# A change to a kernel

A Trainium2 kernel in raw Bass. Each change is traced through the code before it is run; then its result is given, and at the end why.

## The inputs

From the reference program:

~~~python
kernel_name = 'mk_seq_preln_d1_jaxref_r4_848234'
_drawn_inputs = setup_inputs
def setup_inputs(seed: int=0):
    np.random.seed(seed)
    _w = jnp.asarray
    def _L0_attn_setup():
        import jax, jax.numpy as jnp
        import numpy as np
        N_EMBD = 256
        N_HEAD = 16
        HEAD_DIM = N_EMBD // N_HEAD
        LATENT_DIM = N_EMBD // 2
        B, T = (4, 512)
        key = jax.random.key(seed)
        ks = jax.random.split(key, 5)
        def init(k, fan_in, fan_out):
            bound = 1.0 / np.sqrt(fan_in)
            return jax.random.uniform(k, (fan_in, fan_out), jnp.float32, -bound, bound)
        return {'x': jax.random.normal(ks[0], (B, T, N_EMBD), jnp.float32), 'Wc_down': init(ks[1], N_EMBD, LATENT_DIM), 'Wq_up': init(ks[2], LATENT_DIM, N_EMBD), 'Wkv_up': init(ks[3], LATENT_DIM, 2 * HEAD_DIM), 'Wc_proj': init(ks[4], N_EMBD, N_EMBD)}
    _L0_attn_in = _L0_attn_setup()
    def _L0_ffn_setup():
        import jax, jax.numpy as jnp
        import numpy as np
        B, S, N_EMBD = (4, 1024, 256)
        HIDDEN = 4 * N_EMBD
        M_BITS_FC = 3
        M_BITS_PROJ = 3
        BLOCK_K = 32
        def block_quant(v, m_bits, bk):
            *lead, K = v.shape
            vb = v.reshape(*lead, K // bk, bk)
            amax = jnp.max(jnp.abs(vb), axis=-1, keepdims=True)
            tiny = jnp.asarray(2.0 ** (-126), v.dtype)
            e = jnp.floor(jnp.log2(jnp.maximum(amax, tiny)))
            scale = jnp.exp2(e - m_bits)
            q = jnp.round(vb / scale) * scale
            q = vb + jax.lax.stop_gradient(q - vb)
            return q.reshape(v.shape)
        def lowprec_linear(x, w, b, m_bits, bk):
            xq = block_quant(x, m_bits, bk)
            wq = block_quant(w, m_bits, bk)
            return jnp.einsum('bsk,nk->bsn', xq, wq) + b
        key = jax.random.key(seed)
        k0, k1, k2 = jax.random.split(key, 3)
        x = jax.random.normal(k0, (B, S, N_EMBD), jnp.float32)
        w_fc = jax.random.normal(k1, (HIDDEN, N_EMBD), jnp.float32) * (1.0 / np.sqrt(N_EMBD))
        b_fc = jnp.zeros((HIDDEN,), jnp.float32)
        w_proj = jax.random.normal(k2, (N_EMBD, HIDDEN), jnp.float32) * (1.0 / np.sqrt(HIDDEN))
        b_proj = jnp.zeros((N_EMBD,), jnp.float32)
        return {'x': x, 'w_fc': w_fc, 'b_fc': b_fc, 'w_proj': w_proj, 'b_proj': b_proj}
    _L0_ffn_in = _L0_ffn_setup()
    _d = {'L0_attn_x': _L0_attn_in['x'], 'L0_attn_Wc_down': _L0_attn_in['Wc_down'], 'L0_attn_Wq_up': _L0_attn_in['Wq_up'], 'L0_attn_Wkv_up': _L0_attn_in['Wkv_up'], 'L0_attn_Wc_proj': _L0_attn_in['Wc_proj'], 'L0_ffn_w_fc': _L0_ffn_in['w_fc'], 'L0_ffn_b_fc': _L0_ffn_in['b_fc'], 'L0_ffn_w_proj': _L0_ffn_in['w_proj'], 'L0_ffn_b_proj': _L0_ffn_in['b_proj']}
    _x0 = _d['L0_attn_x']
    _d['L0_attn_x'] = jax.random.normal(jax.random.fold_in(jax.random.key(seed), 1), (8, 1024, 256), dtype=_x0.dtype)
    del _x0
    return _d
def setup_inputs(seed=0):
    import zlib
    import numpy as np
    out = dict(_drawn_inputs(seed))
    spreads = {'L0_ffn_b_fc': (0.0, 0.1), 'L0_ffn_b_proj': (0.0, 0.1)}
    factors = {}
    for name, (base, spread) in spreads.items():
        noise = np.random.default_rng([zlib.crc32(name.encode()), seed]).standard_normal(out[name].shape)
        drawn = base * np.exp(spread * noise) if base else spread * noise
        out[name] = jnp.asarray(drawn.astype(out[name].dtype))
    for name, factor in factors.items():
        out[name] = (out[name] * factor).astype(out[name].dtype)
    return out
~~~

## The kernel

This version passes the check below. Parts that the changes do not touch are left out, as marked.

~~~python
from contextlib import ExitStack
import concourse.bass as bass
from concourse import mybir
F32 = mybir.dt.float32
BF16 = mybir.dt.bfloat16
I32 = mybir.dt.int32
ALU = mybir.AluOpType
ACT = mybir.ActivationFunctionType
AX = mybir.AxisListType
P = 128
B, T, C = 8, 1024, 256
H, D = 16, 16
F = 1024
NT = T // P
CHUNK = 512
NCH = T // CHUNK
KC = C // P
KF = F // P
BLK = 32
MBITS = 3
GROUP = 4
NG = H // GROUP
SCALE = 1.0 / float(D) ** 0.5
EPS = 1e-5
SAFE_SCORE = 80.0
SAFE_PRODUCT = 0.95 * SAFE_SCORE / (D * SCALE)
PAIRS = [(0, 0), (0, 1), (1, 0), (0, 2), (1, 1), (2, 0)]
# ... lines 28 to 33 stand in the diff
P_SLOTS = 5
FREE = 1
LAG = 3
def attention_tiles():
    tiles, units = [], []
    for g in range(NG):
        for c in range(NCH):
            for kb in range((c + 1) * CHUNK // P):
                q0 = max(kb * P, c * CHUNK)
# ... lines 43 to 47 left out
                units.append(dict(g=g, c=c, kb=kb, first=kb == 0, last=kb == (c + 1) * CHUNK // P - 1,
                                  tiles=[n for n, t in enumerate(tiles) if t["unit"] == len(units)]))
    return tiles, units
TILES, UNITS = attention_tiles()
NTILE, NUNIT = len(TILES), len(UNITS)
DIAGS = [n for n, t in enumerate(TILES) if t["diag"]]
NYACC = NG * NCH
PV_AT = [u["tiles"][-1] + LAG for u in UNITS]
# ... lines 56 to 73 stand in the diff
def at(table, slot):
    return [k for k, v in table.items() if v == slot]
def wait(eng, sem, value):
    if isinstance(value, int) and value <= 0:
        return
    eng.wait_ge(sem, value)
def hold(eng, sem, tick, value):
    wait(eng, sem, value)
    eng.sem_inc(tick, 1)
def block_kernel(nc, x, wc_down, wq_up, wkv_up, wc_proj, w_fc, b_fc, w_proj, b_proj, out):
    ctx = ExitStack()
    with ctx:
        def sb(name, shape, dt):
            return ctx.enter_context(nc.sbuf_tensor(name, shape, dt))
        def psum(name, shape, dt=F32):
            return ctx.enter_context(nc.psum_tensor(name, shape, dt))
        def sem(name):
            return ctx.enter_context(nc.semaphore(name))
        ident_f = sb("ident_f", [P, P], F32)
# ... lines 93 to 99 stand in the diff
        wq = sb("wq", [P, H * D], F32)
        wkv = sb("wkv", [P, 2 * D], F32)
        wc = sb("wc", [P, KC, C], F32)
        w_fc_t = sb("w_fc_t", [P, KC, F], BF16)
        w_proj_t = sb("w_proj_t", [P, KF, C], BF16)
        xa = sb("xa", [P, NT, C], F32)
        stats = sb("stats", [P, NT, 6], F32)
        mv = sb("mv", [P, NT, 2], F32)
        rstd = sb("rstd", [P, NT], F32)
        xn_t = sb("xn_t", [P, KC, CHUNK], F32)
        lat_t = sb("lat_t", [P, CHUNK], F32)
        qs = sb("qs", [P, KC, 3, T], BF16)
        q_rest = sb("q_rest", [P, KC, CHUNK], F32)
        ks = sb("ks", [D, 3, T], BF16)
# ... lines 114 to 129 stand in the diff
        rstd2 = sb("rstd2", [P, NT], F32)
        xn2 = sb("xn2", [P, NT, C], F32)
        xq = sb("xq", [P, NT, C], BF16)
        xq_t = sb("xq_t", [P, KC, T], BF16)
        x_exp = sb("x_exp", [P, 2, T // BLK], F32)
        h = sb("h", [P, NT, F], F32)
        hq = sb("hq", [P, 2, F], BF16)
# ... lines 137 to 145 left out
        pj = psum("pj", [P, CHUNK])
        fd = psum("fd", [P, CHUNK])
        fd_b = fd[:, :].bitcast(BF16)
        score_b = [score[:, s, :].bitcast(BF16) for s in range(2)]
        w_in = sem("w_in"); ffw_in = sem("ffw_in"); bias_in = sem("bias_in"); bias3_in = sem("bias3_in")
        pool_const = sem("pool_const"); const_ready = sem("const_ready"); ones_ready = sem("ones_ready")
# ... lines 152 to 162 stand in the diff
        ffn1_mm = sem("ffn1_mm"); gelu_done = sem("gelu_done"); hq_done = sem("hq_done"); out_done = sem("out_done")
        rm_mm = sem("rm_mm"); rm_read = sem("rm_read"); rm_max = sem("rm_max"); rm_split = sem("rm_split")
        rm_tr = sem("rm_tr"); rm_rows = sem("rm_rows"); rm_in = sem("rm_in")
# ... lines 166 to 182 stand in the diff
            return exps.unsqueeze(2).broadcast_to([P, exps.shape[1], BLK])
        def p_view(t, slot):
            n = len(t["heads"])
            return probs[:, slot, 0:n * t["step"]].rearrange("p (n w) -> p n w", n=n)[:, :, 0:t["w"]]
# ... lines 187 to 190 left out
        def run(eng, step):
# ... lines 192 to 196 left out
            step(B, False, False, True)
        @block.sync
        def _(sp):
            sp.sem_inc(out_done, FREE)
            sp.dma_start(xa[:, :, :], x_v[0]).then_inc(x_in, 16)
            sp.dma_start(wd[:, :, :], wc_down.rearrange("(k p) n -> p k n", p=P)).then_inc(w_in, 16)
# ... lines 203 to 239 stand in the diff
                    flag = sp.value_load(safe[0:1, 0:1], min_val=0, max_val=1)
                    with sp.If(flag > 0):
                        sp.sem_inc(rm_in, RM_IN)
# ... lines 243 to 280 stand in the diff
            gp = nc.gpsimd
            gp.memset(ident_f[:, :], 0.0).then_inc(pool_const, 1)
            gp.memset(ident_b[:, :], 0.0).then_inc(pool_const, 1)
            gp.memset(future[:, :], 0.0).then_inc(pool_const, 1)
            gp.memset(ones3[:, :], 0.0).then_inc(pool_const, 1)
            gp.memset(neg_half[:, :], -0.5)
# ... lines 287 to 289 left out
            gp.memset(bias3[:, :], 0.0).then_inc(pool_const, 1)
# ... lines 291 to 296 left out
            gp.memset(ones3[0:3, :], 1.0).then_inc(const_ready, 1)
            def mask(b, n):
                t = TILES[n]
                hold(pool, exp_done, pool_tick, b * NTILE + n + 1)
                v = p_view(t, n % P_SLOTS)[:, :, 0:P]
                gp.affine_select(out=v, in_=v, compare_op=ALU.is_ge, fill=0.0, base=0,
                                 pattern=[[0, len(t["heads"])], [1, P]], channel_multiplier=-1).then_inc(mask_done, 1)
            def inverse_deviation(mv_, rstd_, mv_sem, rstd_sem, c):
                hold(pool, mv_sem, pool_tick, c * NT + NT)
# ... lines 306 to 355 stand in the diff
            run(pool, step)
        @block.scalar
        def _(act):
            def exp_tile(b, n, slot):
                t = TILES[n]
                wait(act, s_mm, b * NTILE + n + 1)
                before = n - P_SLOTS
                unit = TILES[before]["unit"] - NUNIT * (before < 0)
                wait(act, pv_done, b * NUNIT + unit + 1)
                nc.scalar.activation(p_view(t, n % P_SLOTS), score_view(t, slot), ACT.Exp, scale=SCALE).then_inc(exp_done, 1)
            def gelu_tile(a, j, slot):
# ... lines 367 to 373 stand in the diff
                        exp_tile(b, n, pos % 2)
                    else:
                        gelu_tile(b - 1, n, pos % 2)
            run(act, step)
        @block.vector
        def _(dve):
            v = nc.vector
            def exponents(exps, src, done, count):
                v.tensor_reduce(exps, src, AX.X, ALU.max, apply_absolute_value=True).then_inc(done, 1)
                wait(dve, done, count + 1)
                bits = exps.bitcast(I32)
                v.tensor_scalar(bits, bits, EXP_MASK, HALF_BIT, op0=ALU.bitwise_and, op1=ALU.bitwise_or).then_inc(done, 1)
                wait(dve, done, count + 2)
                v.scalar_tensor_tensor(src, bcast(exps), ROUND, src, op0=ALU.mult, op1=ALU.add).then_inc(done, 1)
            def quantise(dst, exps, src, done, count):
                exponents(exps, src, done, count)
                wait(dve, done, count + 3)
                v.scalar_tensor_tensor(dst, bcast(exps), -ROUND, src, op0=ALU.mult, op1=ALU.add).then_inc(done, 1)
            def blocks(ap):
                return ap.rearrange("p (n k) -> p n k", k=BLK)
# ... lines 394 to 413 stand in the diff
                        unit = b * NRM + qb * H + hh
                        dve.wait_ge(rm_max, unit + FREE)
                        dve.wait_ge(rm_mm, unit + 1)
                        if qb:
# ... lines 418 to 426 left out
                v.tensor_tensor(nm_rest[:, :, :], neg_max[:, :, :], nm_parts[:, :, 0, :], op=ALU.subtract).then_inc(rm_split, 1)
# ... lines 428 to 430 left out
                v.tensor_tensor(nm_rest[:, :, :], nm_rest[:, :, :], nm_parts[:, :, 1, :], op=ALU.subtract).then_inc(rm_split, 1)
# ... lines 432 to 434 left out
                v.tensor_copy(nm_t[:, :], score_b[1][0:3 * H, 0:T]).then_inc(rm_rows, 1)
            def no_row_maxima(b):
                dve.sem_inc(rm_read, NRM)
# ... lines 438 to 447 stand in the diff
                if kind == "T":
                    v.tensor_copy(xn_t[:, piece[2], :], pj[:, :]).then_inc(pj_read, 1)
                elif kind == "LAT":
# ... lines 451 to 466 stand in the diff
                                  pj[:, 0:4 * D].rearrange("p (j d) -> p j d", d=D)).then_inc(pj_read, 1)
                else:
                    v.tensor_reduce(bound[0:1, 0:2], pj[0:1, 0:2 * P].rearrange("a (n p) -> a n p", n=2), AX.X,
                                    ALU.max).then_inc(pj_read, 1)
                    wait(dve, pj_read, c * N_PROJECT + N_PROJECT)
                    v.tensor_tensor(bound[0:1, 2:3], bound[0:1, 0:1], bound[0:1, 1:2], op=ALU.mult).then_inc(flag_done, 1)
                    wait(dve, flag_done, 3 * c + 1)
                    v.tensor_scalar(bound[0:1, 3:4], bound[0:1, 2:3], SAFE_PRODUCT, None, op0=ALU.is_le).then_inc(flag_done, 1)
                    wait(dve, flag_done, 3 * c + 2)
                    v.tensor_copy(safe[0:1, 0:1], bound[0:1, 3:4]).then_inc(flag_done, 1)
            def feed_piece(a, piece):
                wait(dve, fd_mm, a * N_FEED + FEED.index(piece) + 1)
                kind, n = piece
# ... lines 480 to 497 left out
            def quantise_x(a, u):
                wait(dve, xn2_done, a * NT + 4 * u + 4)
                half = slice(4 * u, 4 * u + 4)
                quantise(blocks(xq[:, half, :].rearrange("p j c -> p (j c)")), x_exp[:, u, :],
                         blocks(xn2[:, half, :].rearrange("p j c -> p (j c)")), xq_done, a * 8 + 4 * u)
            def quantise_h(a, j):
                wait(dve, gelu_done, a * NT + j + 1)
                if j >= 2:
                    wait(dve, fd_mm, a * N_FEED + FEED.index(("HT", j - 2)) + 1)
                quantise(blocks(hq[:, j % 2, :]), h_exp[:, j % 2, :], blocks(h[:, j, :]), hq_done, (a * NT + j) * 4 + FREE)
            def copy_y(b, n):
# ... lines 509 to 520 stand in the diff
                    v.bn_stats(stats[:, j, :], xa[:, j, :]).then_inc(ln1_stats, 1)
                if i == NT // 2 - 1:
                    hold(dve, ln1_stats, dve_tick, c * NT + NT)
# ... lines 524 to 533 stand in the diff
                    wait(dve, s_mm, b * NTILE)
                    v.tensor_copy(k_rows[0:MAXROW, :], k_next[:, :]).then_inc(k_ready, 1)
                    hold(dve, flag_done, dve_tick, 3 * b + 3)
# ... lines 537 to 541 left out
                for s in range(NTILE):
                    if attend and s == LAG:
                        wait(dve, pv_done, b * NUNIT)
                        wait(dve, pj_read, (b + 1) * N_PROJECT)
                        v.tensor_copy(v_ones[:, :, 0:D], v_next[:, :, :]).then_inc(v_ready, 1)
                    if project:
                        for piece in at(PROJECT_AT, s):
# ... lines 549 to 559 stand in the diff
                            quantise_h(b - 1, QUANT_H_AT.index(s))
                    for n, u in enumerate(UNITS):
                        if attend and u["last"] and PV_AT[n] == s:
                            copy_y(b, n)
                        if feed and u["last"] and PV_AT[n] - NTILE == s:
                            copy_y(b - 1, n)
                    for m in range(KC):
                        if attend and RECIP_AT[m] == s:
                            reciprocals(b, m)
                        if feed and RECIP_AT[m] - NTILE == s:
                            reciprocals(b - 1, m)
            run(dve, step)
        @block.tensor
# ... lines 573 to 597 stand in the diff
                    with pe.Fori(0, H) as hh:
                        pe.wait_ge(rm_read, b * NRM + qb * H + hh + FREE)
                        nk = qb * P + P
                        for k0 in range(0, nk, CHUNK):
                            k1 = min(nk, k0 + CHUNK)
                            last = mm(score[:, 0, k0:k1], q_rows[0:MAXROW, hh, qb * P:qb * P + P],
                                      k_rows[0:MAXROW, k0:k1], start=True, stop=True)
                        last.then_inc(rm_mm, 1)
                hold(pe, rm_split, pe_tick, 5 * b + 5)
                for qb in range(NT):
                    last = transpose(score_b[1][0:3 * H, qb * P:qb * P + P],
                                     nm_parts[:, qb, :, :].rearrange("p s h -> p (s h)"), ident_b[:, :])
                last.then_inc(rm_tr, 1)
                wait(pe, rm_rows, b + 1)
# ... lines 612 to 625 stand in the diff
                if kind == "S":
                    wait(pe, exp_done, b * NTILE + n + 1)
                else:
                    wait(pe, gelu_done, b * NT - NT + n + 1)
            def products(b, n):
                u = UNITS[n]
                e = u["g"] * NCH + u["c"]
                wait(pe, exp_done, b * NTILE + u["tiles"][-1] + 1)
                masks = sum(d <= u["tiles"][-1] for d in DIAGS)
                if TILES[u["tiles"][-1]]["diag"]:
# ... lines 636 to 640 left out
                for i in u["tiles"]:
                    t = TILES[i]
                    q = t["q0"] - t["c"] * CHUNK
                    for k, j in enumerate(t["heads"]):
                        last = mm(yacc[32 * j:32 * j + 32, e % 2, q:q + t["w"]], v_ones[:, u["kb"], :],
                                  p_view(t, i % P_SLOTS)[:, k, :], start=u["first"], stop=u["last"])
                last.then_inc(pv_done, 1)
            def project_piece(c, piece):
                idx = c * N_PROJECT + PROJECT.index(piece)
                wait(pe, pj_read, idx)
                kind = piece[0]
                if kind == "T":
                    _, u, k = piece
                    wait(pe, xn_done, c * NT + 4 * u + 4)
                    for i in range(4):
                        last = transpose(pj[:, i * P:i * P + P], xa[:, 4 * u + i, k * P:k * P + P], ident_f[:, :])
                elif kind == "LAT":
                    for k in range(KC):
                        last = mm(pj[:, :], wd[:, k, :], xn_t[:, k, :], start=k == 0, stop=k == KC - 1)
                elif kind == "Q":
                    last = mm(pj[:, :], wq[:, piece[2] * P:piece[2] * P + P], lat_t[:, :], start=True, stop=True)
                elif kind == "K":
                    last = mm(pj[0:D, :], wkv[:, 0:D], lat_t[:, :], start=True, stop=True)
                elif kind == "V":
                    for i in range(4):
                        last = mm(pj[:, i * D:i * D + D], lat_t[:, i * P:i * P + P], wkv[:, D:2 * D], start=True, stop=True)
# ... lines 667 to 671 left out
            def feed_piece(a, piece):
# ... lines 673 to 681 left out
                elif kind == "XT":
                    wait(pe, xq_done, a * 8 + 4 * n + 4)
                    for k in range(KC):
                        for i in range(4):
                            last = transpose(fd_b[:, k * CHUNK + i * P:k * CHUNK + i * P + P],
                                             xq[:, 4 * n + i, k * P:k * P + P], ident_b[:, :])
                elif kind == "HT":
                    wait(pe, hq_done, (a * NT + n) * 4 + 4 + FREE)
                    for k in range(KF):
                        last = transpose(fd_b[:, k * P:k * P + P], hq[:, n % 2, k * P:k * P + P], ident_b[:, :])
                else:
                    mm(fd[:, 0:C], ones3[:, :], bias3[:, F:F + C], start=True, stop=False)
                    for k in range(KF):
                        last = mm(fd[:, 0:C], hq_t[:, n % 2, k, :], w_proj_t[:, k, :], start=False, stop=k == KF - 1)
                last.then_inc(fd_mm, 1)
            def hidden(b, j, slot, user):
# ... lines 698 to 700 left out
                for half in range(2):
                    o = score[:, slot, half * CHUNK:(half + 1) * CHUNK]
                    cols = slice(half * CHUNK, (half + 1) * CHUNK)
                    mm(o, ones3[:, :], bias3[:, cols], start=True, stop=False)
                    for k in range(KC):
                        last = mm(o, xq_t[:, k, j * P:j * P + P], w_fc_t[:, k, cols], start=False, stop=k == KC - 1)
                last.then_inc(ffn1_mm, 1)
            def step(b, project, attend, feed):
# ... lines 709 to 717 left out
                users = [("S", NTILE - 2 - NTILE), ("S", NTILE - 1 - NTILE)] + order
                pos = {x: i for i, x in enumerate(order)}
                for s in range(NTILE):
                    if attend:
                        i = pos["S", s]
                        scores(b, s, i % 2, users[i])
# ... lines 724 to 729 stand in the diff
                        if s == FFN1_AT:
                            for j in range(NT):
                                i = pos["G", j]
                                hidden(b, j, i % 2, users[i])
                    for n in range(NUNIT):
                        if attend and PV_AT[n] == s:
# ... lines 736 to 756 left out
~~~

## The check

Each version is built for the chip and then run in the instruction-level simulator with its race detector on. The run must end, and the outputs must be finite and agree with the reference within bounds. A version can fail by a data race, a semaphore race, a deadlock, NaN or inf, wrong values, a read of memory that it has not written, or a refusal by the build. The simulator fills memory that was never written with NaN and refuses most reads of bytes that still belong to an earlier tile. The race detector takes semaphore waits and drains, with what follows from them, as order. Queue order serves between TensorE's matmuls and transposes, except in the row-tile case below; on another engine it does not order a compute instruction's write after an earlier compute instruction's read, whatever the distance. It also counts as data races, when nothing orders them, two engines on one PSUM bank and 32-partition quadrant, reads included; two matmuls from different row tiles of one tiling mode into one bank and quadrant; and two Pool instructions in which different Q7 cores both read or both write the same 16 partitions, the cores being counted from each operand's start partition. A wait on an engine's compute instruction covers its earlier compute instructions. Most reads of SBUF or PSUM bytes last written under another tensor's name are refused, padding included.

## Change 1, to the kernel above

~~~diff
--- before.py
+++ after.py
@@ -28,6 +28,7 @@
 NP_ = len(PAIRS)
 MAXROW = NP_ * D
 KROWS = MAXROW + 3
+PART3 = 2 * D
 EXP_MASK = 0x7F800000
 HALF_BIT = 0x00400000
 ROUND = float(2 ** (23 - MBITS))
@@ -56,18 +57,22 @@
 Y_AT = [PV_AT[n] for n, u in enumerate(UNITS) if u["last"]]
 PROJECT = [("T", 0, 0), ("T", 0, 1), ("LAT", 0), ("Q", 0, 0), ("Q", 0, 1), ("K", 0), ("V", 0),
            ("T", 1, 0), ("T", 1, 1), ("LAT", 1), ("Q", 1, 0), ("Q", 1, 1), ("K", 1), ("V", 1), ("FLAG",)]
-PROJECT_AT = dict(zip(PROJECT, [14, 15, 17, 19, 20, 23, 24, 31, 33, 36, 39, 42, 45, 48, 58]))
+PROJECT_AT = dict(zip(PROJECT, [12, 13, 15, 18, 20, 22, 24, 31, 33, 36, 39, 42, 45, 48, 53]))
 FEED = [("PROJ", t) for t in range(NT // 2)] + [("XT", u) for u in range(2)]
 FEED += [x for j in range(NT) for x in (("HT", j), ("F2", j))]
-FEED_AT = dict(zip(FEED, [8, 9, 10, 11, 21, 22] + [x for j in range(NT) for x in (30 + 6 * j, 33 + 6 * j)]))
-FFN1_AT = 25
-QUANT_X_AT = [18, 19]
-QUANT_H_AT = [27 + 6 * j for j in range(NT)]
+FEED_AT = dict(zip(FEED, [15, 16, 17, 18, 25, 26] + [x for j in range(NT) for x in (34 + 6 * j, 37 + 6 * j)]))
+FFN1_AT = 28
+QUANT_X_AT = [22, 23]
+QUANT_H_AT = [29 + 6 * j for j in range(NT)]
 LN1_AT = [4, 5, 6, 7]
-NORM1_AT = [8, 9, 10, 11]
-NORM2_AT = [13, 14, 15, 16]
-RECIP_AT = [Y_AT[3] + 3, Y_AT[7] + 3]
-AMAX_AT = 53
+RSTD1_AT, NORM1_AT = 8, [10, 11]
+AMAX_AT = 50
+RSTD2_AT, NORM2_AT = 19, [20, 21]
+RECIP_AT = [Y_AT[3] + 5, Y_AT[7] + 5]
+SCALE_AT = [Y_AT[3] + 11, Y_AT[7] + 11]
+WEIGHT_QUANT_AT = [9, 12]
+WEIGHTS = [(w, i) for w in ("fc", "proj") for i in range(2)]
+WEIGHTS_AT = dict(zip(WEIGHTS, [18, 21, 24, 27]))
 N_PROJECT, N_FEED = len(PROJECT), len(FEED)
 def ring(attend, feed):
     return [x for n in range(NTILE) for x in [("S", n)] * attend + [("G", j) for j in range(NT) if n == FFN1_AT] * feed]
@@ -93,7 +98,7 @@
         ident_b = sb("ident_b", [P, P], BF16)
         future = sb("future", [P, P], F32)
         neg_half = sb("neg_half", [P, NT], F32)
-        zero_rows = sb("zero_rows", [3, T], BF16)
+        zero_rows = sb("zero_rows", [D, T], BF16)
         ones3 = sb("ones3", [P, P], BF16)
         bias3 = sb("bias3", [P, F + C], BF16)
         wd = sb("wd", [P, KC, P], F32)
@@ -114,16 +119,19 @@
         k_rest = sb("k_rest", [D, CHUNK], F32)
         k_next = sb("k_next", [MAXROW, T], BF16)
         v_next = sb("v_next", [P, NT, D], F32)
+        amax_q = sb("amax_q", [P, KC * NCH], F32)
+        amax_k = sb("amax_k", [D, NCH], F32)
         amax = sb("amax", [P, 2], F32)
         bound = sb("bound", [1, 4], F32)
         safe = sb("safe", [1, 1], I32)
-        q_rows = sb("q_rows", [KROWS, H, T], BF16)
+        q_rows = sb("q_rows", [MAXROW + D, H, T], BF16)
         k_rows = sb("k_rows", [KROWS, T], BF16)
         v_ones = sb("v_ones", [P, NT, 2 * D], F32)
         probs = sb("probs", [P, P_SLOTS, 2 * CHUNK], F32)
         y_raw = sb("y_raw", [P, 2, T], F32)
         y_t = sb("y_t", [P, KC, T], F32)
         den = sb("den", [P, KC, T], F32)
+        den_dense = sb("den_dense", [P, KC, 8 * T // P], F32)
         x1 = sb("x1", [P, NT, C], F32)
         stats2 = sb("stats2", [P, NT, 6], F32)
         mv2 = sb("mv2", [P, NT, 2], F32)
@@ -152,11 +160,12 @@
         wquant = sem("wquant"); w_tr = sem("w_tr"); w_ready = sem("w_ready"); bias_split = sem("bias_split")
         x_in = sem("x_in"); ln1_stats = sem("ln1_stats"); ln1_mv = sem("ln1_mv"); ln1_rstd = sem("ln1_rstd")
         xn_done = sem("xn_done"); pj_mm = sem("pj_mm"); pj_read = sem("pj_read"); q_hi = sem("q_hi"); q_lo = sem("q_lo")
-        k_hi = sem("k_hi"); k_lo = sem("k_lo"); k_in = sem("k_in"); q_in = [sem(f"q_in{g}") for g in range(NG)]
-        amax_done = sem("amax_done"); flag_done = sem("flag_done")
+        k_hi = sem("k_hi"); k_lo = sem("k_lo"); k_in = sem("k_in"); q_out = sem("q_out"); q_in = [sem(f"q_in{m}") for m in range(KC)]; zeros_out = sem("zeros_out")
+        amax_parts = sem("amax_parts"); amax_done = sem("amax_done"); flag_done = sem("flag_done")
         k_ready = sem("k_ready"); v_ready = sem("v_ready")
         s_mm = sem("s_mm"); exp_done = sem("exp_done"); mask_done = sem("mask_done"); pv_done = sem("pv_done")
-        y_read = sem("y_read"); y_in = [sem(f"y_in{i}") for i in range(2)]
+        y_read = sem("y_read"); y_out = [sem(f"y_out{i}") for i in range(2)]; y_in = sem("y_in")
+        den_in = sem("den_in"); rden_out = sem("rden_out")
         recip_done = sem("recip_done"); yn_done = sem("yn_done")
         x1_in = sem("x1_in"); fd_mm = sem("fd_mm"); fd_read = sem("fd_read"); ln2_stats = sem("ln2_stats")
         ln2_mv = sem("ln2_mv"); ln2_rstd = sem("ln2_rstd"); xn2_done = sem("xn2_done"); xq_done = sem("xq_done")
@@ -166,17 +175,19 @@
         pool_tick = sem("pool_tick"); dve_tick = sem("dve_tick"); sp_tick = sem("sp_tick"); pe_tick = sem("pe_tick")
         NRM = NT * H
         RM_IN = 3 * H * 16
-        Q_IN = (NP_ * GROUP + 1) * 16
+        Q_IN = NP_ * 16
         K_IN = NP_ * 16
-        Y_IN = 2 * GROUP * 16
         x_v = x.rearrange("b (j p) c -> b p j c", p=P)
         out_v = out.rearrange("b (j p) c -> b p j c", p=P)
+        q_dram = nc.dram_tensor("q_dram", (H, PART3, 3, T), BF16, kind="Internal").ap()
+        y_dram = nc.dram_tensor("y_dram", (H, 2 * D, T), F32, kind="Internal").ap()
+        rden_dram = nc.dram_tensor("rden_dram", (H, T), F32, kind="Internal").ap()
         w_fc_raw = h[:, 0:2, :].rearrange("p a (t k) -> p (a t) k", k=C)
         w_proj_raw = h[:, 2:4, :]
-        w_fc_q = probs[:, 0, :].bitcast(BF16)
-        w_proj_q = probs[:, 1, :].bitcast(BF16)
-        bias_row = y_t[0:1, :, :].rearrange("p k t -> p (k t)")[:, 0:F + C]
-        bias_parts = den[0:1, :, :].rearrange("p k t -> p (k t)").bitcast(BF16)[:, 0:3 * (F + C)].rearrange(
+        w_fc_q = xq[:, :, :].rearrange("p j c -> p (j c)")
+        w_proj_q = hq[:, :, :].rearrange("p a f -> p (a f)")
+        bias_row = xn2[0:1, :, :].rearrange("p k t -> p (k t)")[:, 0:F + C]
+        bias_parts = x1[0:1, :, :].rearrange("p k t -> p (k t)").bitcast(BF16)[:, 0:3 * (F + C)].rearrange(
             "p (s n) -> p s n", s=3)
         w_exp = [x_exp[:, :, :].rearrange("p a n -> p (a n)"), h_exp[:, :, :].rearrange("p a n -> p (a n)")]
         def bcast(exps):
@@ -203,37 +214,51 @@
             sp.dma_start(wq[:, :], wq_up).then_inc(w_in, 16)
             sp.dma_start(wkv[:, :], wkv_up).then_inc(w_in, 16)
             sp.dma_start(wc[:, :, :], wc_proj.rearrange("(k p) n -> p k n", p=P)).then_inc(w_in, 16)
+            sp.dma_start(bias_row[0:1, 0:F], b_fc.rearrange("(a n) -> a n", a=1)).then_inc(bias_in, 16)
+            sp.dma_start(bias_row[0:1, F:F + C], b_proj.rearrange("(a n) -> a n", a=1)).then_inc(bias_in, 16)
             sp.dma_start(w_fc_raw, w_fc.rearrange("(t p) k -> p t k", p=P)).then_inc(ffw_in, 16)
             sp.dma_start(w_proj_raw, w_proj.rearrange("(t p) k -> p t k", p=P)).then_inc(ffw_in, 16)
-            sp.dma_start(bias_row[0:1, 0:F], b_fc.rearrange("(a n) -> a n", a=1)).then_inc(bias_in, 16)
-            sp.dma_start(bias_row[0:1, F:F + C], b_proj.rearrange("(a n) -> a n", a=1)).then_inc(bias_in, 16)
-            sp.wait_ge(bias_split, 5)
             sp.wait_ge(const_ready, 1)
-            for s in range(3):
-                sp.dma_start(bias3[s:s + 1, :], bias_parts[0:1, s, :]).then_inc(bias3_in, 16)
-            def spread_queries(c, g):
-                m = g * GROUP // 8
-                hold(sp, q_lo, sp_tick, c * 8 + 2 * (2 + m) + 2)
-                wait(sp, s_mm, c * NTILE - NTILE + (g + 1) * NTILE // NG)
+            sp.dma_start(q_dram[:, D:PART3, 2, :].rearrange("h d t -> d h t"),
+                         zero_rows[:, :].unsqueeze(1).broadcast_to([D, H, T])).then_inc(zeros_out, 16)
+            def heads(m):
+                return slice(8 * m, 8 * m + 8)
+            def store_queries(c, m):
+                hold(sp, q_lo, sp_tick, c * 4 + 2 + m + 1)
+                wait(sp, q_in[m], c * Q_IN)
+                sp.dma_start(q_dram[heads(m), 0:D, :, :].rearrange("h d a t -> h d (a t)"),
+                             qs[:, m, :, :].rearrange("p a t -> p (a t)")).then_inc(q_out, 16)
+            def spread_queries(c, m):
+                wait(sp, q_out, c * 32 + 16 * m + 16)
+                wait(sp, s_mm, c * NTILE - NTILE + (m + 1) * NTILE // KC)
                 for i, (a, _) in enumerate(PAIRS):
-                    for hh in range(g * GROUP, (g + 1) * GROUP):
-                        r = hh % 8 * D
-                        sp.dma_start(q_rows[i * D:(i + 1) * D, hh, :], qs[r:r + D, m, a, :]).then_inc(q_in[g], 16)
-                sp.dma_start(q_rows[MAXROW:KROWS, g * GROUP:(g + 1) * GROUP, :],
-                             zero_rows[:, :].unsqueeze(1).broadcast_to([3, GROUP, T])).then_inc(q_in[g], 16)
+                    rows = PART3 if a == 2 else D
+                    sp.dma_start(q_rows[i * D:i * D + rows, heads(m), :],
+                                 q_dram[heads(m), 0:rows, a, :].rearrange("h d t -> d h t")).then_inc(q_in[m], 16)
             def spread_keys(c):
-                wait(sp, k_lo, c * 4 + 4)
+                wait(sp, k_lo, c * 2 + 2)
                 wait(sp, k_ready, c)
                 for i, (_, a) in enumerate(PAIRS):
                     sp.dma_start(k_next[i * D:(i + 1) * D, :], ks[:, a, :]).then_inc(k_in, 16)
-            def gather_y(b, g):
+            def store_y(b, g):
+                if g % 2 == 0:
+                    wait(sp, y_in, (2 * b + g // 2 - 1) * 32)
                 wait(sp, y_read, b * NYACC + 2 * g + 2)
-                if g == 0:
+                sp.dma_start(y_dram[g * GROUP:(g + 1) * GROUP].rearrange("h d t -> (h d) t"),
+                             y_raw[:, g % 2, :]).then_inc(y_out[g % 2], 16)
+            def gather_y(b, m):
+                for i in range(2):
+                    wait(sp, y_out[i], (2 * b + m + 1) * 16)
+                wait(sp, rden_out, (2 * b + m) * 16)
+                sp.dma_start(den_dense[:, m, :], y_dram[heads(m), D, :].rearrange("h (c n) -> h c n", c=P // 8)).then_inc(den_in, 16)
+                if m == 0:
                     wait(sp, fd_mm, b * N_FEED - N_FEED + NT // 2)
-                for j in range(GROUP):
-                    r, m = (g * GROUP + j) % 8 * D, (g * GROUP + j) // 8
-                    for dst, r0 in ((y_t, 32 * j), (den, 32 * j + D)):
-                        sp.dma_start(dst[r:r + D, m, :], y_raw[r0:r0 + D, g % 2, :]).then_inc(y_in[g % 2], 16)
+                sp.dma_start(y_t[:, m, :], y_dram[heads(m), 0:D, :]).then_inc(y_in, 16)
+                wait(sp, recip_done, 2 * b + m + 1)
+                sp.dma_start(rden_dram[heads(m), :].rearrange("h (c n) -> (h c) n", c=P // 8),
+                             den_dense[:, m, :]).then_inc(rden_out, 16)
+                wait(sp, rden_out, (2 * b + m + 1) * 16)
+                sp.dma_start(den[:, m, :], rden_dram[heads(m), :].unsqueeze(1).broadcast_to([8, D, T])).then_inc(y_in, 16)
             def step(b, project, attend, feed):
                 if attend:
                     hold(sp, flag_done, sp_tick, 3 * b + 3)
@@ -243,38 +268,47 @@
                 if project and attend:
                     wait(sp, pj_mm, b * N_PROJECT + PROJECT.index(("T", 1, 1)) + 1)
                     sp.dma_start(xa[:, :, :], x_v[b + 1]).then_inc(x_in, 16)
-                if feed:
-                    gather_y(b - 1, NG - 1)
                 if attend:
-                    spread_queries(b, NG - 1)
+                    spread_queries(b, 1)
                     with sp.If(flag < 1):
                         row_maxima(b)
                 if feed:
                     wait(sp, out_done, 16 * b - 16 + FREE)
                     sp.dma_start(x1[:, :, :], x_v[b - 1]).then_inc(x1_in, 16)
+                    store_y(b - 1, 3)
+                    gather_y(b - 1, 1)
+                if attend and not feed:
+                    sp.wait_ge(bias_split, 5)
+                    for s in range(3):
+                        sp.dma_start(bias3[s:s + 1, :], bias_parts[0:1, s, :]).then_inc(bias3_in, 16)
                 if attend:
+                    store_y(b, 0)
+                    store_y(b, 1)
                     gather_y(b, 0)
-                    gather_y(b, 1)
                 if project:
+                    store_queries(b + 1, 0)
+                    store_queries(b + 1, 1)
                     spread_keys(b + 1)
                     spread_queries(b + 1, 0)
-                    spread_queries(b + 1, 1)
                 if attend:
-                    gather_y(b, 2)
-                if project:
-                    spread_queries(b + 1, 2)
+                    store_y(b, 2)
                 if feed:
                     wait(sp, fd_read, b * N_FEED + FREE)
                     sp.dma_start(out_v[b - 1], x1[:, :, :]).then_inc(out_done, 16)
             def row_maxima(b):
-                for g in range(NG):
-                    wait(sp, q_in[g], (b + 1) * Q_IN)
+                for m in range(KC):
+                    wait(sp, q_in[m], (b + 1) * Q_IN)
                 wait(sp, rm_rows, b + 1)
                 for s in range(3):
                     for hh in range(H):
                         sp.dma_start(q_rows[MAXROW + s:MAXROW + s + 1, hh, :],
                                      nm_t[s * H + hh:s * H + hh + 1, :]).then_inc(rm_in, 16)
             run(sp, step)
+            sp.wait_ge(zeros_out, 16)
+            sp.wait_ge(q_out, 32 * B)
+            sp.wait_ge(rden_out, 32 * B)
+            for i in range(2):
+                sp.wait_ge(y_out[i], 32 * B)
             sp.wait_ge(out_done, 16 * B + FREE)
         @block.gpsimd
         def _(pool):
@@ -306,50 +340,35 @@
                 gp.tensor_scalar(rstd_[:, :], mv_[:, :, 1], EPS, None, op0=ALU.add).then_inc(rstd_sem, 1)
                 hold(pool, rstd_sem, pool_tick, 2 * c + 1)
                 gp.tensor_tensor(rstd_[:, :], rstd_[:, :], neg_half[:, :], op=ALU.pow).then_inc(rstd_sem, 1)
-            def normalise(dst, src, mv_, rstd_, rstd_sem, done, c, tiles):
-                hold(pool, rstd_sem, pool_tick, 2 * c + 2)
-                for j in tiles:
-                    gp.tensor_scalar(dst[:, j, :], src[:, j, :], mv_[:, j, 0:1], rstd_[:, j:j + 1],
-                                     op0=ALU.subtract, op1=ALU.mult).then_inc(done, 1)
-            def low_parts(parts, rest, read, read_at, lo, lo_at):
-                hold(pool, read, pool_tick, read_at)
-                gp.tensor_copy(parts[1], rest).then_inc(lo, 1)
-                hold(pool, lo, pool_tick, lo_at + 1)
+            def third_part(parts, rest, hi, hi_at, lo):
+                hold(pool, hi, pool_tick, hi_at)
                 gp.tensor_tensor(parts[2], rest, parts[1], op=ALU.subtract).then_inc(lo, 1)
             def project_piece(c, piece):
-                done = c * N_PROJECT + PROJECT.index(piece) + 1
                 if piece[0] == "Q":
                     _, u, m = piece
                     cols = slice(u * CHUNK, (u + 1) * CHUNK)
-                    low_parts([qs[:, m, i, cols] for i in range(3)], q_rest[:, m, :], pj_read, done,
-                              q_lo, c * 8 + 2 * (2 * u + m))
+                    third_part([qs[:, m, i, cols] for i in range(3)], q_rest[:, m, :], q_hi, c * 8 + 2 * (2 * u + m) + 2, q_lo)
                 elif piece[0] == "K":
                     u = piece[1]
                     cols = slice(u * CHUNK, (u + 1) * CHUNK)
-                    low_parts([ks[:, i, cols] for i in range(3)], k_rest[:, :], pj_read, done, k_lo, c * 4 + 2 * u)
+                    third_part([ks[:, i, cols] for i in range(3)], k_rest[:, :], k_hi, c * 4 + 2 * u + 2, k_lo)
             def scale_outputs(b, m):
-                hold(pool, recip_done, pool_tick, 2 * b + m + 1)
+                hold(pool, y_in, pool_tick, (2 * b + m + 1) * 32)
                 gp.tensor_tensor(y_t[:, m, :], y_t[:, m, :], den[:, m, :], op=ALU.mult).then_inc(yn_done, 1)
             def step(b, project, attend, feed):
                 for s in range(NTILE):
                     if project:
-                        if s == NORM1_AT[0]:
+                        if s == RSTD1_AT:
                             inverse_deviation(mv, rstd, ln1_mv, ln1_rstd, b + 1)
-                        if s in NORM1_AT:
-                            i = NORM1_AT.index(s)
-                            normalise(xa, xa, mv, rstd, ln1_rstd, xn_done, b + 1, [2 * i, 2 * i + 1])
                         for piece in at(PROJECT_AT, s):
                             project_piece(b + 1, piece)
                     if feed:
-                        if s == NORM2_AT[0]:
+                        if s == RSTD2_AT:
                             inverse_deviation(mv2, rstd2, ln2_mv, ln2_rstd, b - 1)
-                        if s in NORM2_AT:
-                            i = NORM2_AT.index(s)
-                            normalise(xn2, x1, mv2, rstd2, ln2_rstd, xn2_done, b - 1, [2 * i, 2 * i + 1])
                     for m in range(KC):
-                        if attend and RECIP_AT[m] == s:
+                        if attend and SCALE_AT[m] == s:
                             scale_outputs(b, m)
-                        if feed and RECIP_AT[m] - NTILE == s:
+                        if feed and SCALE_AT[m] - NTILE == s:
                             scale_outputs(b - 1, m)
                     if attend and TILES[s]["diag"]:
                         mask(b, s)
@@ -367,7 +386,6 @@
                 wait(act, ffn1_mm, a * NT + j + 1)
                 wait(act, hq_done, a * 4 * NT + FREE)
                 nc.scalar.activation(h[:, j, :], score[:, slot, :], ACT.Gelu).then_inc(gelu_done, 1)
-            act.wait_ge(w_ready, 2)
             def step(b, project, attend, feed):
                 for pos, (kind, n) in enumerate(ring(attend, feed)):
                     if kind == "S":
@@ -394,20 +412,23 @@
             for free in (fd_read, hq_done, rm_read, rm_max):
                 dve.sem_inc(free, FREE)
             v.memset(k_rows[MAXROW:KROWS, :], 1.0).then_inc(ones_ready, 1)
-            dve.wait_ge(ffw_in, 32)
-            quantise(blocks(w_fc_q), w_exp[0], blocks(h[:, 0:2, :].rearrange("p a k -> p (a k)")), wquant, 0)
-            quantise(blocks(w_proj_q), w_exp[1], blocks(h[:, 2:4, :].rearrange("p a k -> p (a k)")), wquant, 4)
-            dve.wait_ge(bias_in, 32)
-            for i in range(3):
-                v.tensor_copy(bias_parts[0:1, i, :], bias_row[0:1, :]).then_inc(bias_split, 1)
-                dve.wait_ge(bias_split, 2 * i + 1)
-                if i < 2:
-                    v.tensor_tensor(bias_row[0:1, :], bias_row[0:1, :], bias_parts[0:1, i, :], op=ALU.subtract).then_inc(bias_split, 1)
-                    dve.wait_ge(bias_split, 2 * i + 2)
-            dve.wait_ge(w_tr, 1)
-            v.tensor_copy(w_fc_t[:, :, :].rearrange("p k n -> p (k n)"), score_b[0]).then_inc(w_ready, 1)
-            dve.wait_ge(w_tr, 2)
-            v.tensor_copy(w_proj_t[:, :, :].rearrange("p k n -> p (k n)"), score_b[1]).then_inc(w_ready, 1)
+            def split_biases():
+                dve.wait_ge(bias_in, 32)
+                for i in range(3):
+                    v.tensor_copy(bias_parts[0:1, i, :], bias_row).then_inc(bias_split, 1)
+                    dve.wait_ge(bias_split, 2 * i + 1)
+                    if i < 2:
+                        v.tensor_tensor(bias_row, bias_row, bias_parts[0:1, i, :], op=ALU.subtract).then_inc(bias_split, 1)
+                        dve.wait_ge(bias_split, 2 * i + 2)
+            def quantise_weights(i):
+                dve.wait_ge(ffw_in, 32)
+                raw = blocks(h[:, 2 * i:2 * i + 2, :].rearrange("p a k -> p (a k)"))
+                quantise(blocks((w_fc_q, w_proj_q)[i]), w_exp[i], raw, wquant, 4 * i)
+            def weight_piece(piece):
+                w, i = piece
+                dve.wait_ge(w_tr, WEIGHTS.index(piece) + 1)
+                dst = (w_fc_t if w == "fc" else w_proj_t)[:, :, :].rearrange("p k n -> p (k n)")
+                v.tensor_copy(dst[:, i * 1024:(i + 1) * 1024], fd_b).then_inc(w_ready, 1)
             def row_maxima(b):
                 for qb in range(NT):
                     with dve.Fori(0, H) as hh:
@@ -438,10 +459,13 @@
                 dve.sem_inc(rm_max, NRM)
                 dve.sem_inc(rm_split, 5)
                 dve.sem_inc(rm_rows, 1)
-            def first_parts(parts, rest, src, hi, hi_at):
-                v.tensor_copy(parts, src).then_inc(hi, 1)
+            def first_parts(parts, rest, src, hi, hi_at, read_at, largest_):
+                v.tensor_copy(parts[0], src).then_inc(hi, 1)
                 wait(dve, hi, hi_at + 1)
-                v.tensor_tensor(rest, src, parts, op=ALU.subtract).then_inc(pj_read, 1)
+                v.tensor_tensor(rest, src, parts[0], op=ALU.subtract).then_inc(pj_read, 1)
+                wait(dve, pj_read, read_at)
+                v.tensor_copy(parts[1], rest).then_inc(hi, 1)
+                v.tensor_reduce(largest_, parts[0], AX.X, ALU.max, apply_absolute_value=True).then_inc(amax_parts, 1)
             def project_piece(c, piece):
                 wait(dve, pj_mm, c * N_PROJECT + PROJECT.index(piece) + 1)
                 kind = piece[0]
@@ -451,16 +475,19 @@
                     v.tensor_copy(lat_t[:, :], pj[:, :]).then_inc(pj_read, 1)
                 elif kind == "Q":
                     _, u, m = piece
-                    for g in (2 * m, 2 * m + 1):
-                        wait(dve, q_in[g], c * Q_IN)
                     n = 2 * u + m
-                    wait(dve, q_lo, c * 8 + 2 * n - 2)
-                    first_parts(qs[:, m, 0, u * CHUNK:(u + 1) * CHUNK], q_rest[:, m, :], pj[:, :], q_hi, c * 4 + n)
+                    wait(dve, q_out, c * 32)
+                    wait(dve, q_lo, c * 4 + n - 1)
+                    cols = slice(u * CHUNK, (u + 1) * CHUNK)
+                    first_parts([qs[:, m, i, cols] for i in range(2)], q_rest[:, m, :], pj[:, :], q_hi, c * 8 + 2 * n,
+                                c * N_PROJECT + PROJECT.index(piece) + 1, amax_q[:, n:n + 1])
                 elif kind == "K":
                     u = piece[1]
                     wait(dve, k_in, c * K_IN)
-                    wait(dve, k_lo, c * 4 + 2 * u)
-                    first_parts(ks[:, 0, u * CHUNK:(u + 1) * CHUNK], k_rest[:, :], pj[0:D, :], k_hi, c * 2 + u)
+                    wait(dve, k_lo, c * 2 + u)
+                    cols = slice(u * CHUNK, (u + 1) * CHUNK)
+                    first_parts([ks[:, i, cols] for i in range(2)], k_rest[:, :], pj[0:D, :], k_hi, c * 4 + 2 * u,
+                                c * N_PROJECT + PROJECT.index(piece) + 1, amax_k[:, u:u + 1])
                 elif kind == "V":
                     u = piece[1]
                     v.tensor_copy(v_next[:, 4 * u:4 * u + 4, :],
@@ -509,12 +536,16 @@
                 u = UNITS[n]
                 e = u["g"] * NCH + u["c"]
                 wait(dve, pv_done, b * NUNIT + n + 1)
-                wait(dve, y_in[u["g"] % 2], (2 * b + u["g"] // 2) * Y_IN)
+                wait(dve, y_out[u["g"] % 2], (2 * b + u["g"] // 2) * 16)
                 v.tensor_copy(y_raw[:, u["g"] % 2, u["c"] * CHUNK:(u["c"] + 1) * CHUNK], yacc[:, e % 2, :]).then_inc(y_read, 1)
             def reciprocals(b, m):
-                for i in range(2):
-                    wait(dve, y_in[i], (2 * b + m + 1) * Y_IN)
-                v.reciprocal(den[:, m, :], den[:, m, :]).then_inc(recip_done, 1)
+                wait(dve, den_in, (2 * b + m + 1) * 16)
+                v.reciprocal(den_dense[:, m, :], den_dense[:, m, :]).then_inc(recip_done, 1)
+            def normalise(dst, src, mv_, rstd_, rstd_sem, done, c, half):
+                hold(dve, rstd_sem, dve_tick, 2 * c + 2)
+                for j in range(4 * half, 4 * half + 4):
+                    v.tensor_scalar(dst[:, j, :], src[:, j, :], mv_[:, j, 0:1], rstd_[:, j:j + 1],
+                                    op0=ALU.subtract, op1=ALU.mult).then_inc(done, 1)
             def statistics(c, i):
                 wait(dve, x_in, c * 16 + 16)
                 for j in (2 * i, 2 * i + 1):
@@ -524,10 +555,9 @@
                     for j in range(NT):
                         v.bn_aggr(mv[:, j, :], stats[:, j, :]).then_inc(ln1_mv, 1)
             def largest(c):
-                wait(dve, q_hi, c * 4 + 4)
-                wait(dve, k_hi, c * 2 + 2)
-                v.tensor_reduce(amax[:, 0:1], qs[:, :, 0, :], AX.XY, ALU.max, apply_absolute_value=True).then_inc(amax_done, 1)
-                v.tensor_reduce(amax[0:D, 1:2], ks[:, 0, :], AX.X, ALU.max, apply_absolute_value=True).then_inc(amax_done, 1)
+                wait(dve, amax_parts, (c + 1) * 6)
+                v.tensor_reduce(amax[:, 0:1], amax_q[:, :], AX.X, ALU.max).then_inc(amax_done, 1)
+                v.tensor_reduce(amax[0:D, 1:2], amax_k[:, :], AX.X, ALU.max).then_inc(amax_done, 1)
             def step(b, project, attend, feed):
                 if attend:
                     wait(dve, k_in, (b + 1) * K_IN)
@@ -549,11 +579,22 @@
                             project_piece(b + 1, piece)
                         if s in LN1_AT:
                             statistics(b + 1, LN1_AT.index(s))
+                        if s in NORM1_AT:
+                            normalise(xa, xa, mv, rstd, ln1_rstd, xn_done, b + 1, NORM1_AT.index(s))
                         if s == AMAX_AT:
                             largest(b + 1)
+                    if attend and not feed:
+                        if s == 0:
+                            split_biases()
+                        if s in WEIGHT_QUANT_AT:
+                            quantise_weights(WEIGHT_QUANT_AT.index(s))
+                        for piece in at(WEIGHTS_AT, s):
+                            weight_piece(piece)
                     if feed:
                         for piece in at(FEED_AT, s):
                             feed_piece(b - 1, piece)
+                        if s in NORM2_AT:
+                            normalise(xn2, x1, mv2, rstd2, ln2_rstd, xn2_done, b - 1, NORM2_AT.index(s))
                         if s in QUANT_X_AT:
                             quantise_x(b - 1, QUANT_X_AT.index(s))
                         if s in QUANT_H_AT:
@@ -573,25 +614,25 @@
         def _(pe):
             mm, transpose = nc.tensor.matmul, nc.tensor.transpose
             pe.wait_ge(const_ready, 1)
-            pe.wait_ge(wquant, 4)
-            for k in range(KC):
-                for t in range(KF):
-                    last = transpose(score_b[0][:, k * F + t * P:k * F + t * P + P],
-                                     w_fc_q[:, t * C + k * P:t * C + k * P + P], ident_b[:, :])
-            last.then_inc(w_tr, 1)
-            pe.wait_ge(wquant, 8)
-            for k in range(KF):
-                for t in range(KC):
-                    last = transpose(score_b[1][:, k * C + t * P:k * C + t * P + P],
-                                     w_proj_q[:, t * F + k * P:t * F + k * P + P], ident_b[:, :])
-            last.then_inc(w_tr, 1)
-            pe.wait_ge(w_ready, 2)
             pe.wait_ge(ones_ready, 1)
             pe.wait_ge(w_in, 64)
-            pe.wait_ge(bias3_in, 48)
+            def weight_piece(piece):
+                w, i = piece
+                n = WEIGHTS.index(piece)
+                wait(pe, wquant, 4 if w == "fc" else 8)
+                wait(pe, w_ready, n)
+                if w == "fc":
+                    for t in range(KF):
+                        last = transpose(fd_b[:, t * P:t * P + P], w_fc_q[:, t * C + i * P:t * C + i * P + P], ident_b[:, :])
+                else:
+                    for k in range(4):
+                        for t in range(KC):
+                            at_ = t * F + (4 * i + k) * P
+                            last = transpose(fd_b[:, k * C + t * P:k * C + t * P + P], w_proj_q[:, at_:at_ + P], ident_b[:, :])
+                last.then_inc(w_tr, 1)
             def row_maxima(b):
-                for g in range(NG):
-                    wait(pe, q_in[g], (b + 1) * Q_IN)
+                for m in range(KC):
+                    wait(pe, q_in[m], (b + 1) * Q_IN)
                 wait(pe, k_ready, b + 1)
                 hold(pe, exp_done, pe_tick, b * NTILE)
                 for qb in range(NT):
@@ -612,14 +653,14 @@
             def scores(b, n, slot, user):
                 t = TILES[n]
                 slot_free(b, user)
-                if n % (NTILE // NG) == 0:
-                    wait(pe, q_in[t["g"]], (b + 1) * Q_IN)
+                if n % (NTILE // KC) == 0:
+                    wait(pe, q_in[t["g"] // 2], (b + 1) * Q_IN)
                 if n == 0:
                     wait(pe, k_ready, b + 1)
                     wait(pe, rm_in, (b + 1) * RM_IN)
                 for i, j in enumerate(t["heads"]):
                     last = mm(score[:, slot, i * t["step"]:i * t["step"] + t["w"]], k_rows[:, t["kb"] * P:t["kb"] * P + P],
-                              q_rows[:, t["g"] * GROUP + j, t["q0"]:t["q0"] + t["w"]], start=True, stop=True)
+                              q_rows[0:KROWS, t["g"] * GROUP + j, t["q0"]:t["q0"] + t["w"]], start=True, stop=True)
                 last.then_inc(s_mm, 1)
             def slot_free(b, user):
                 kind, n = user
@@ -724,6 +765,12 @@
                     if project:
                         for piece in at(PROJECT_AT, s):
                             project_piece(b + 1, piece)
+                    if attend and not feed:
+                        for piece in at(WEIGHTS_AT, s):
+                            weight_piece(piece)
+                        if s == NTILE - 1:
+                            pe.wait_ge(bias3_in, 48)
+                            pe.wait_ge(w_ready, len(WEIGHTS))
                     if feed:
                         for piece in at(FEED_AT, s):
                             feed_piece(b - 1, piece)
~~~

### Trace

1. Hunks in order.
- Constants: `PART3` = 32; new slot tables, `WEIGHTS_AT`, `SCALE_AT`.
- SBUF: `zero_rows` [16,T], `q_rows` 112 rows, new `amax_q`, `amax_k`, `den_dense`.
- Semaphores: `q_out`, `q_in` per m, `zeros_out`, `amax_parts`, `y_out`, `y_in`, `den_in`, `rden_out`.
- DRAM: `q_dram`, `y_dram`, `rden_dram`; weight and bias staging move to `xq`, `hq`, `xn2`, `x1`.
- SP: queries and y go through DRAM; `bias3` load moves into step 0.
- Pool: only the third part, `scale_outputs` waits on `y_in`.
- ACT: `wait_ge(w_ready, 2)` removed.
- DVE: weight work moves into step 0; second part, `normalise`, partial maxima, dense reciprocal.
- PE: weight transposes into `fd_b` in step 0; `q_in` per m.

2. Zero fill of `q_dram`. The DMA writes `q_dram[:, 16:32, 2, :]` and increments `zeros_out` by 16. `spread_queries` reads those rows for `a == 2` (`rows = PART3`), pair i = 5, landing in `q_rows[80:112]`. Is the read ordered after the fill? The waits before it are `q_lo`, `q_in`, `q_out`, `k_lo`, `k_ready`, `s_mm`. The only printed wait on `zeros_out` is `sp.wait_ge(zeros_out, 16)` after `run(sp, step)`. The `q_out` wait concerns another DMA. The Trainium skill, "DMA: Bandwidth & Descriptors", says a DMA reading what an earlier one wrote must wait on that DMA's semaphore and that sharing the queue is no substitute. It adds that a semaphore write is strongly ordered per DMA engine, but no printed wait before the read is on `zeros_out`. The SP block is printed without a gap around these lines; `run` (lines 192 to 196) is left out. On the printed lines the first `spread_queries(0, 0)`, in the prologue step, is an unordered read after write in DRAM.

3. `zero_rows` grows from 3 to 16 rows; its memset lies in omitted lines 287 to 296. `sp.wait_ge(const_ready, 1)` stays before the read.

4. `q_out`. `store_queries(c,0)` holds `q_lo` ≥ 4c+3, `store_queries(c,1)` holds 4c+4. Pool gives one `q_lo` per Q piece, four per c, order (0,0),(0,1),(1,0),(1,1), so the counts match. Both stores increment `q_out` by 16, with no wait on `q_out` between them: store 1 is issued after only `q_lo` and `q_in[1]`. `spread_queries(c,0)` then waits `q_out` ≥ 32c+16. For c = 0 the value 16 can be reached by store 1's increments, or a mix, while store 0 is still in flight. The same skill page describes this failure of two in-flight DMAs on one semaphore. That is a wait different increments can meet, and it stands first in `spread_queries(0,0)`, before the DMA of step 2. `spread_queries(c,1)` waits 32c+32 with exactly both stores issued, which is a full count. DVE's `wait(dve, q_out, c * 32)` is also full: the next stores need `q_lo`, which follows DVE's own writes.

5. Is store 1 truly unordered with the 16 wait? It is issued before the wait on the same SP stream, and its completion is asynchronous; nothing requires store 0's completion before store 1's increment. Between them and the wait is `spread_keys(0)`, waiting `k_lo` ≥ 2 and `k_ready` ≥ 0 (skipped). Neither depends on `q_out` for c = 0. The ambiguity is present on every schedule. If `q_out` = 16 is not accepted as covering store 0, the reads of `q_dram[0:8]` are also unordered.

6. `y_in`. Per `gather_y` two DMAs (`y_t`, `den`), 32 in all. Pool holds (2b+m+1)·32: b=0, m=0 gives 32. Can the next gather's increments fill it? `gather_y(0,1)` issues after `store_y(0,3)`; `store_y(0,2)` waits `y_in` ≥ (0+1−1)·32 = 0, skipped. So before `gather_y(0,1)` SP has not waited on `y_in` ≥ 32. Its `y_t` DMA needs `y_out` waits, hence `y_read` ≥ 8, hence `pv_done` of the last unit, which follows masks Pool issues after its hold at slot `Y_AT[3]+11`, provided a diagonal tile follows in step 0; the last group has such tiles. That orders Pool's wait before the later increments. Closed by the mask chain.

7. `y_dram` reuse. `store_y(b,0)` for b = 1 waits `y_in` ≥ 32, covering `gather_y(0,0)` reads of heads 0 to 7; the `den_dense` read is covered through `recip_done`. `store_y(1,2)` waits 64 for `gather_y(0,1)`. By then `gather_y(1,0)` has been issued too, with increments up to 96. In step 1 the order is `gather_y(0,1)`, `store_y(1,0)` (waits 32), `store_y(1,1)`, `gather_y(1,0)`, `store_y(1,2)` (waits 64). Pool's wait for 64 at `SCALE_AT[1]−NTILE` precedes the masks that `gather_y(1,0)` depends on, so the count was already full if that slot is early in the step; the tile count is in omitted lines. This arises later than step 4 in any case.

8. `den_dense` rewrite: `wait(sp, rden_out, (2b+m)·16)` covers the earlier store from it. `den` and `y_t` rewrites follow `fd_mm` of the PROJ pieces at m = 0, which read both halves. `y_out[i]` has one DMA in flight each, gated by `y_read` and DVE's `y_out` wait.

9. `first_parts`. `parts[1]` reads `rest` after `wait(dve, pj_read, read_at)`; the reduce reads `parts[0]` after the `hi` wait. `q_hi` counts two per piece: 8c+2n+1, then +2, matching Pool's hold. `wait q_lo ≥ 4c+n−1` covers piece n−2, the last user of `q_rest[:, m]`. `amax_parts` is 4+2 = 6 per c. The rewrite of `amax_q` after `largest` is covered by later `pj_read` waits on DVE's own FLAG reduce.

10. Weights in step 0. PE transposes into `fd_b` after `wquant` and `w_ready` ≥ n; DVE copies after `w_tr` ≥ n+1; 1024 bf16 fill one bank. PE waits `w_ready` 4 and `bias3_in` 48 before feed work. Gelu's write of `h` follows `ffn1_mm`, after those waits, so the removed ACT wait is covered. `quantise_x` overwrites `xq` after DVE saw `w_tr` 4. The `x1` load of step 1 overwrites `bias_parts`, read by the `bias3` DMAs: SP reaches it after `spread_queries(1,1)` waits `s_mm` ≥ NTILE, which PE increments at slot NTILE−1 just before its `bias3_in` wait. Step 1's `hold(flag_done, 6)` comes from slot 53, also earlier. This is a possible later race, in step 1.

11. Slots. DVE `normalise` at 10, 11 follows Pool's `rstd` at 8; T at 12 needs `xn_done` 4. Feed: PROJ 15 to 18, `rstd2` 19, norm 20, 21, quantise 22, 23, XT 25, 26, FFN1 28, last F2 at 79. No cycle appears in the printed orders. SBUF per partition grows by about 2.5 KiB; the total cannot be formed.

12. Forecast. Two faults meet in the prologue's `spread_queries(0,0)`, both on every schedule. The ambiguous `q_out` ≥ 16 wait executes first; the unordered read of the zero rows follows in the sixth DMA after it. The semaphore race is expected first, with a DRAM data race the close alternative if the detector credits the 16 to one store. The `x1` overwrite ranks last.

Verdict before the run: it fails with a semaphore race (chance of passing: 4 in 100).

### Result

The version failed with a semaphore race.

~~~text
SemaphoreRace: SP (I-78) waits for semaphore $123 q_out >= 16, which can be met by SP (I-66) (incremented it to 16) and also by SP (I-69) (incremented it to 32): on hardware the wait may pass after either.
~~~

## Trying a fix

Step 4 found this. SP (I-66) and (I-69) are the prologue's two stores, raising q_out to 16 and 32; SP (I-78) is the wait in spread_queries(0, 0). Each m needs its own semaphore. Step 2 names a missing DMA completion wait and step 10 a possible one; both get a wait here too.

~~~diff
--- before.py
+++ after.py
@@ -161,5 +161,5 @@
         x_in = sem("x_in"); ln1_stats = sem("ln1_stats"); ln1_mv = sem("ln1_mv"); ln1_rstd = sem("ln1_rstd")
         xn_done = sem("xn_done"); pj_mm = sem("pj_mm"); pj_read = sem("pj_read"); q_hi = sem("q_hi"); q_lo = sem("q_lo")
-        k_hi = sem("k_hi"); k_lo = sem("k_lo"); k_in = sem("k_in"); q_out = sem("q_out"); q_in = [sem(f"q_in{m}") for m in range(KC)]; zeros_out = sem("zeros_out")
+        k_hi = sem("k_hi"); k_lo = sem("k_lo"); k_in = sem("k_in"); q_out = [sem(f"q_out{m}") for m in range(KC)]; q_in = [sem(f"q_in{m}") for m in range(KC)]; zeros_out = sem("zeros_out")
         amax_parts = sem("amax_parts"); amax_done = sem("amax_done"); flag_done = sem("flag_done")
         k_ready = sem("k_ready"); v_ready = sem("v_ready")
@@ -222,4 +222,5 @@
             sp.dma_start(q_dram[:, D:PART3, 2, :].rearrange("h d t -> d h t"),
                          zero_rows[:, :].unsqueeze(1).broadcast_to([D, H, T])).then_inc(zeros_out, 16)
+            sp.wait_ge(zeros_out, 16)
             def heads(m):
                 return slice(8 * m, 8 * m + 8)
@@ -228,7 +229,7 @@
                 wait(sp, q_in[m], c * Q_IN)
                 sp.dma_start(q_dram[heads(m), 0:D, :, :].rearrange("h d a t -> h d (a t)"),
-                             qs[:, m, :, :].rearrange("p a t -> p (a t)")).then_inc(q_out, 16)
+                             qs[:, m, :, :].rearrange("p a t -> p (a t)")).then_inc(q_out[m], 16)
             def spread_queries(c, m):
-                wait(sp, q_out, c * 32 + 16 * m + 16)
+                wait(sp, q_out[m], c * 16 + 16)
                 wait(sp, s_mm, c * NTILE - NTILE + (m + 1) * NTILE // KC)
                 for i, (a, _) in enumerate(PAIRS):
@@ -275,4 +276,5 @@
                 if feed:
                     wait(sp, out_done, 16 * b - 16 + FREE)
+                    wait(sp, bias3_in, 48)
                     sp.dma_start(x1[:, :, :], x_v[b - 1]).then_inc(x1_in, 16)
                     store_y(b - 1, 3)
@@ -306,5 +308,6 @@
             run(sp, step)
             sp.wait_ge(zeros_out, 16)
-            sp.wait_ge(q_out, 32 * B)
+            for m in range(KC):
+                sp.wait_ge(q_out[m], 16 * B)
             sp.wait_ge(rden_out, 32 * B)
             for i in range(2):
@@ -477,5 +480,5 @@
                     _, u, m = piece
                     n = 2 * u + m
-                    wait(dve, q_out, c * 32)
+                    wait(dve, q_out[m], c * 16)
                     wait(dve, q_lo, c * 4 + n - 1)
                     cols = slice(u * CHUNK, (u + 1) * CHUNK)
~~~

Each q_out[m] has one DMA in flight: the next store follows q_lo, which follows DVE's wait for the last one. The zero rows and the bias3 loads are now complete before their bytes are read or overwritten. One semaphore is added, no memory. The added waits depend only on DMAs already issued, so no cycle arises. The risk left is a fault hidden behind this first message, in the y path or in left-out lines. Chance of passing: 77 in 100.

The patched version passed the check.

The run confirms that splitting `q_out` by m removes the reported race; no chip run was made. It is a cure and keeps the change's DRAM path. The waits on `zeros_out` and `bias3_in` came in the same patch. The `zeros_out` wait stands earlier than needed: it has to come only before the first `spread_queries`. The trailing wait on it is now redundant.

## Why change 1 failed

The rule is stated by the message and by the Trainium skill, "DMA: Bandwidth & Descriptors": two DMAs in flight on one semaphore let the later one's increments fill the earlier one's count. A chip could therefore read heads 0 to 7 of `q_dram` before they have landed (not run). Before the change no store to DRAM stood in between: `q_rows` was filled straight from `qs`, and each `q_in[g]` was awaited at its full count.

The trace in hindsight. Steps 4 and 5 decided it, and the message confirms that this wait is reported before step 2's zero-row read. Step 8 is right that "`y_out[i]` has one DMA in flight each": `copy_y` waits on `y_out` before the copy whose `y_read` the next store on it needs. Its "PROJ pieces at m = 0, which read both halves" rested on left-out lines. Step 11's "about 2.5 KiB" is too high: `den_dense` adds 2·64·4 = 512 bytes, the two maxima tensors 24 bytes of data, and the added rows of `q_rows` and `zero_rows` are partitions. Steps 3, 6 and 7 rested on left-out lines. Step 10's `x1` doubt is closed in the patched version by SP's wait on `bias3_in`; whether the check would have reported step 2's read was not run.

To carry over. When a change puts two DMAs on one semaphore, check every wait for less than their summed increment: unless the second DMA is ordered after that wait or after the first's completion, give each its own semaphore or wait for the full sum.
